# Retuned issue-order planner of the attention stage: look-ahead depth, priority biases and load timing

A Trainium2 kernel in raw Bass, reviewed for correctness before it was run.

## The reference

~~~python
import numpy as np
import jax
import jax.numpy as jnp
def _softmax(x, axis=-1):
    return jax.nn.softmax(x, axis=axis)
def _gelu(x):
    return jax.nn.gelu(x, approximate=True)
def _silu(x):
    return jax.nn.silu(x)
def _sigmoid(x):
    return jax.nn.sigmoid(x)
def _layernorm(x, axis=-1, eps=1e-05):
    m = jnp.mean(x, axis=axis, keepdims=True)
    v = jnp.var(x, axis=axis, keepdims=True)
    return (x - m) / jnp.sqrt(v + eps)
def _scatter_add(tgt, idx, src, axis=0):
    return tgt.at[idx].add(src)
def _segment_sum(src, seg, n):
    return jax.ops.segment_sum(src, seg, n)
kernel_name = 'mk_seq_preln_d1_jaxref_r4_5abbea'
def setup_inputs(seed: int=0):
    np.random.seed(seed)
    _w = jnp.asarray
    def _L0_attn_setup():
        import jax, jax.numpy as jnp
        import numpy as np
        import math
        B, T, C = (2, 512, 256)
        H, L = (16, 64)
        DH = C // H
        DHE = DH // 2
        THETA = 10000.0
        def _rope_cache(t, dim):
            inv_freq = 1.0 / THETA ** (jnp.arange(0, dim, 2, dtype=jnp.float32) / dim)
            freqs = jnp.arange(t, dtype=jnp.float32)[:, None] * inv_freq[None, :]
            emb = jnp.concatenate((freqs, freqs), axis=-1)
            return (jnp.cos(emb), jnp.sin(emb))
        def _apply_rope(x, cos, sin):
            x1 = x[..., 0::2]
            x2 = x[..., 1::2]
            rot = jnp.stack((-x2, x1), axis=-1).reshape(x.shape)
            return x * cos[None, None] + rot * sin[None, None]
        key = jax.random.key(seed)
        ks = jax.random.split(key, 10)
        s = 0.02
        return {'x': jax.random.normal(ks[0], (B, T, C), jnp.float32), 'Wq_down': jax.random.normal(ks[1], (C, H * L), jnp.float32) * s, 'Wk_down': jax.random.normal(ks[2], (C, H * L), jnp.float32) * s, 'Wv_down': jax.random.normal(ks[3], (C, H * L), jnp.float32) * s, 'Wq_up_c': jax.random.normal(ks[4], (L, DHE), jnp.float32) * s, 'Wq_up_e': jax.random.normal(ks[5], (L, DHE), jnp.float32) * s, 'Wk_up_c': jax.random.normal(ks[6], (L, DHE), jnp.float32) * s, 'Wk_up_e': jax.random.normal(ks[7], (L, DHE), jnp.float32) * s, 'Wv_up': jax.random.normal(ks[8], (L, DH), jnp.float32) * s, 'Wc': jax.random.normal(ks[9], (C, C), jnp.float32) * s}
    _L0_attn_in = _L0_attn_setup()
    def _L0_ffn_setup():
        import jax, jax.numpy as jnp
        import numpy as np
        HIDDEN = 256
        NUM_EXPERTS = 8
        TOP_K = 2
        B, S = (4, 256)
        key = jax.random.key(seed)
        ks = jax.random.split(key, 8)
        H, E = (HIDDEN, NUM_EXPERTS)
        sc = lambda fan_in: 1.0 / np.sqrt(fan_in)
        x = jax.random.normal(ks[0], (B, S, H), dtype=jnp.float32)
        Wr = jax.random.uniform(ks[1], (H, E), minval=-sc(H), maxval=sc(H), dtype=jnp.float32)
        br = jax.random.uniform(ks[2], (E,), minval=-sc(H), maxval=sc(H), dtype=jnp.float32)
        W1 = jax.random.uniform(ks[3], (E, H, 2 * H), minval=-sc(H), maxval=sc(H), dtype=jnp.float32)
        b1 = jax.random.uniform(ks[4], (E, 2 * H), minval=-sc(H), maxval=sc(H), dtype=jnp.float32)
        W2 = jax.random.uniform(ks[5], (E, 2 * H, H), minval=-sc(2 * H), maxval=sc(2 * H), dtype=jnp.float32)
        b2 = jax.random.uniform(ks[6], (E, H), minval=-sc(2 * H), maxval=sc(2 * H), dtype=jnp.float32)
        return {'x': x, 'Wr': Wr, 'br': br, 'W1': W1, 'b1': b1, 'W2': W2, 'b2': b2}
    _L0_ffn_in = _L0_ffn_setup()
    _d = {'L0_attn_x': _L0_attn_in['x'], 'L0_attn_Wq_down': _L0_attn_in['Wq_down'], 'L0_attn_Wk_down': _L0_attn_in['Wk_down'], 'L0_attn_Wv_down': _L0_attn_in['Wv_down'], 'L0_attn_Wq_up_c': _L0_attn_in['Wq_up_c'], 'L0_attn_Wq_up_e': _L0_attn_in['Wq_up_e'], 'L0_attn_Wk_up_c': _L0_attn_in['Wk_up_c'], 'L0_attn_Wk_up_e': _L0_attn_in['Wk_up_e'], 'L0_attn_Wv_up': _L0_attn_in['Wv_up'], 'L0_attn_Wc': _L0_attn_in['Wc'], 'L0_ffn_Wr': _L0_ffn_in['Wr'], 'L0_ffn_br': _L0_ffn_in['br'], 'L0_ffn_W1': _L0_ffn_in['W1'], 'L0_ffn_b1': _L0_ffn_in['b1'], 'L0_ffn_W2': _L0_ffn_in['W2'], 'L0_ffn_b2': _L0_ffn_in['b2']}
    _x0 = _d['L0_attn_x']
    _d['L0_attn_x'] = jax.random.normal(jax.random.fold_in(jax.random.key(seed), 1), (4, 2048, 256), dtype=_x0.dtype)
    del _x0
    return _d
def reference(L0_attn_x, L0_attn_Wq_down, L0_attn_Wk_down, L0_attn_Wv_down, L0_attn_Wq_up_c, L0_attn_Wq_up_e, L0_attn_Wk_up_c, L0_attn_Wk_up_e, L0_attn_Wv_up, L0_attn_Wc, L0_ffn_Wr, L0_ffn_br, L0_ffn_W1, L0_ffn_b1, L0_ffn_W2, L0_ffn_b2):
    def _L0_attn_ref(x, Wq_down, Wk_down, Wv_down, Wq_up_c, Wq_up_e, Wk_up_c, Wk_up_e, Wv_up, Wc):
        import jax, jax.numpy as jnp
        import numpy as np
        import math
        B, T, C = (2, 512, 256)
        H, L = (16, 64)
        DH = C // H
        DHE = DH // 2
        THETA = 10000.0
        def _rope_cache(t, dim):
            inv_freq = 1.0 / THETA ** (jnp.arange(0, dim, 2, dtype=jnp.float32) / dim)
            freqs = jnp.arange(t, dtype=jnp.float32)[:, None] * inv_freq[None, :]
            emb = jnp.concatenate((freqs, freqs), axis=-1)
            return (jnp.cos(emb), jnp.sin(emb))
        def _apply_rope(x, cos, sin):
            x1 = x[..., 0::2]
            x2 = x[..., 1::2]
            rot = jnp.stack((-x2, x1), axis=-1).reshape(x.shape)
            return x * cos[None, None] + rot * sin[None, None]
        b, t, c = x.shape
        q_lat = (x @ Wq_down).reshape(b, t, H, L)
        k_lat = (x @ Wk_down).reshape(b, t, H, L)
        v_lat = (x @ Wv_down).reshape(b, t, H, L)
        q_c = jnp.einsum('bthl,ld->bhtd', q_lat, Wq_up_c)
        q_e = jnp.einsum('bthl,ld->bhtd', q_lat, Wq_up_e)
        k_c = jnp.einsum('bthl,ld->bhtd', k_lat, Wk_up_c)
        k_e = jnp.einsum('bthl,ld->bhtd', k_lat, Wk_up_e)
        v = jnp.einsum('bthl,ld->bhtd', v_lat, Wv_up)
        cos, sin = _rope_cache(t, DHE)
        q = jnp.concatenate([q_c, _apply_rope(q_e, cos, sin)], axis=-1)
        k = jnp.concatenate([k_c, _apply_rope(k_e, cos, sin)], axis=-1)
        scale = 1.0 / math.sqrt(DH)
        scores = jnp.einsum('bhqd,bhkd->bhqk', q, k) * scale
        causal = jnp.tril(jnp.ones((t, t), dtype=bool))
        scores = jnp.where(causal[None, None], scores, -jnp.inf)
        att = jax.nn.softmax(scores, axis=-1)
        y = jnp.einsum('bhqk,bhkd->bhqd', att, v)
        y = y.transpose(0, 2, 1, 3).reshape(b, t, c)
        return y @ Wc
    def _L0_ffn_ref(x, Wr, br, W1, b1, W2, b2):
        import jax, jax.numpy as jnp
        import numpy as np
        HIDDEN = 256
        NUM_EXPERTS = 8
        TOP_K = 2
        B, S = (4, 256)
        B_, S_, H = x.shape
        xf = x.reshape(-1, H)
        logits = xf @ Wr + br
        topk_w, topk_idx = jax.lax.top_k(logits, TOP_K)
        topk_w = jax.nn.softmax(topk_w, axis=-1)
        gate = jnp.sum(jax.nn.one_hot(topk_idx, NUM_EXPERTS, dtype=xf.dtype) * topk_w[..., None], axis=1)
        h = jax.nn.relu(jnp.einsum('th,ehf->etf', xf, W1) + b1[:, None, :])
        y = jnp.einsum('etf,efh->eth', h, W2) + b2[:, None, :]
        out = jnp.einsum('te,eth->th', gate, y)
        return out.reshape(B_, S_, H)
    x = L0_attn_x
    x = x + _L0_attn_ref(_layernorm(x, axis=-1), L0_attn_Wq_down, L0_attn_Wk_down, L0_attn_Wv_down, L0_attn_Wq_up_c, L0_attn_Wq_up_e, L0_attn_Wk_up_c, L0_attn_Wk_up_e, L0_attn_Wv_up, L0_attn_Wc)
    x = x + _L0_ffn_ref(_layernorm(x, axis=-1), L0_ffn_Wr, L0_ffn_br, L0_ffn_W1, L0_ffn_b1, L0_ffn_W2, L0_ffn_b2)
    return x
_drawn_inputs = setup_inputs
def setup_inputs(seed=0):
    import zlib
    import numpy as np
    out = dict(_drawn_inputs(seed))
    spreads = {}
    factors = {'L0_attn_Wq_down': 8.0,
     'L0_attn_Wk_down': 8.0,
     'L0_attn_Wv_down': 8.0,
     'L0_attn_Wq_up_c': 8.0,
     'L0_attn_Wq_up_e': 8.0,
     'L0_attn_Wk_up_c': 8.0,
     'L0_attn_Wk_up_e': 8.0,
     'L0_attn_Wv_up': 8.0,
     'L0_attn_Wc': 8.0,
     'L0_ffn_b1': 39.026,
     'L0_ffn_b2': 21.235,
     'L0_ffn_br': 8.0,
     'L0_ffn_W1': 2.785}
    for name, (base, spread) in spreads.items():
        noise = np.random.default_rng([zlib.crc32(name.encode()), seed]).standard_normal(out[name].shape)
        drawn = base * np.exp(spread * noise) if base else spread * noise
        out[name] = jnp.asarray(drawn.astype(out[name].dtype))
    for name, factor in factors.items():
        out[name] = (out[name] * factor).astype(out[name].dtype)
    return out
~~~

## The kernel before

This version passed the check below.

Parts that the change does not touch are left out, as marked.

~~~python
from contextlib import ExitStack
import math
import concourse.bass as bass
from concourse import mybir
P = 128
B, T, C = 4, 2048, 256
H, L, DH = 16, 64, 16
DHE = DH // 2
E, F = 8, 512
EPS = 1e-5
TB = 512
TILES = TB // P
CH = T // TB
NB = B * CH
QT = T // P
CC = C // P
HP = H // 2
GH = 4
HG = H // GH
NG = B * HG
VW = DH + 1
PARTS = 2
PRIMED = 1
ALU = mybir.AluOpType
ACT = mybir.ActivationFunctionType
AX = mybir.AxisListType
# ... lines 27 to 30 left out
RSQRT_MAGIC = float(0x5F3759DF)
# ... lines 32 to 57 left out
LN_STEPS = 5 + 9
# ... lines 59 to 76 left out
def project(nc, x, downs, ups, rope_cos, rope_sin, parts_dram, v_dram):
    NDOWN = 3
    with ExitStack() as ctx:
        def sb(name, shape, dt):
            return ctx.enter_context(nc.sbuf_tensor(name, shape, dt))
        def sem(name):
            return ctx.enter_context(nc.semaphore(name))
        def bank(name):
            return ctx.enter_context(nc.psum_tensor(name, [P, 512], F32))
# ... lines 86 to 144 left out
        PROJ = [(0, 0), (1, 0), (0, 1), (1, 1)]
        block = ctx.enter_context(nc.Block())
        @block.sync
        def _(sp):
# ... lines 149 to 156 left out
            for m, halves in enumerate(ups):
                for half, w in enumerate(halves):
                    for h2 in range(2):
                        rows = slice(h2 * L, (h2 + 1) * L)
                        to = up[rows, m, half, h2, :] if m < 2 else up_v[rows, h2, :]
                        sp.dma_start(to, w).then_inc(ups_in, 16)
            def load_x(n, u):
# ... lines 164 to 250 left out
        def _(dve):
# ... lines 252 to 260 left out
            def normalise(n, u, k):
# ... lines 262 to 268 left out
                last.then_inc(xn_made, 1)
                if isinstance(n, int) and n == 0:
                    fold_low()
            def body(n, u, k, start_next):
                for a in range(CC):
                    dve.wait_ge(xt_hi_made, CC * n + a + 1)
                    nc.vector.tensor_tensor(out=xt_lo[:, u, a, :], in0=ps_t[a][:, :],
                                            in1=xt_hi[:, u, a, :].bitcast(F32),
                                            op=ALU.subtract).then_inc(xt_lo_made, 1)
                start_next()
                dve.wait_ge(turned_split, 2 * n + PRIMED)
                dve.sem_inc(dve_alone, 1)
                for i in range(2):
                    dve.wait_ge(raw_copied, 2 * n + i + 1 + PRIMED)
                    dve.sem_inc(dve_alone, 1)
                    nc.vector.stream_shuffle(swapped[:, i, :], raw[:, i, :],
                                             [j ^ H for j in range(32)]).then_inc(swap_made, 1)
                    nc.vector.tensor_tensor(out=turned[:, i, :], in0=raw[:, i, :],
                                            in1=cos[:, bass.ds(n % CH * TB, TB)],
                                            op=ALU.mult).then_inc(raw_read, 1)
                for i in range(2):
                    dve.wait_ge(part1_made, 4 * n + i + 1)
                    nc.vector.tensor_tensor(out=parts[:, u, i, 1, :], in0=ps_p[i][:, :],
                                            in1=parts[:, u, i, 0, :].bitcast(F32),
                                            op=ALU.subtract).then_inc(plain_made, 1)
                for i in range(2):
                    dve.wait_ge(raw_read, 2 * n + i + 1 + PRIMED)
                    dve.wait_ge(sine_made, 2 * n + i + 1)
                    nc.vector.tensor_tensor(out=turned[:, i, :], in0=turned[:, i, :],
                                            in1=swapped[:, i, :], op=ALU.add).then_inc(turned_made, 1)
            pipeline(dve, normalise, body)
        @block.tensor
        def _(pe):
            pe.sem_inc(xt_turned, PRIMED)
            pe.wait_ge(ident_made, 2)
            pe.wait_ge(downs_in, NDOWN * 16)
            for g in range(NDOWN * 4):
                if g >= 4:
                    pe.wait_ge(down_copied, g - 3)
                for s in range(2):
                    pair = 2 * (g % 4) + s
                    for a in range(CC):
                        at = s * C + a * P
                        last = nc.tensor.transpose(ps_p[g % 4][:, at:at + P],
                                                   down[:, g // 4, a, pair * P:(pair + 1) * P], ident[:, :])
                last.then_inc(down_turned, 1)
            pe.wait_ge(down_copied, NDOWN * 4)
            pe.wait_ge(ups_in, 5 * 2 * 16)
            for m in range(NDOWN):
                for a in range(CC):
                    for pair in range(HP):
                        to = ps_p[m][:, a * C:(a + 1) * C]
                        if m < 2:
                            to = to.rearrange("p (f j h) -> p f j h", f=2, j=DHE)[:, :, :, 2 * pair:2 * pair + 2]
                        else:
                            to = to[:, pair * 2 * DH:(pair + 1) * 2 * DH]
                        last = nc.tensor.matmul(to, down_t[:, m, pair, a * P:(a + 1) * P],
                                                up[:, m, :, :, :].rearrange("p f h j -> p f j h") if m < 2 else
                                                up_v[:, :, :].rearrange("p h d -> p (h d)"),
                                                start=(a == 0 and pair == 0), stop=(a == 1 and pair == HP - 1),
                                                skip_group_check=True)
                last.then_inc(folded, 1)
            pe.wait_ge(w_made, NDOWN)
            with pe.Fori(0, NB // 2) as k:
                for u in range(2):
                    n = 2 * k + u
                    pe.wait_ge(xn_made, n + 1)
                    pe.wait_ge(xt_lo_made, CC * n + PRIMED)
                    for a in range(CC):
                        for j in range(TILES):
                            last = nc.tensor.transpose(ps_t[a][:, j * P:(j + 1) * P],
                                                       xn[:, u, j, a * P:(a + 1) * P], ident[:, :])
                        last.then_inc(xt_turned, 1)
                    pe.wait_ge(xt_lo_made, CC * n + CC + PRIMED)
                    for i, (m, half) in enumerate(PROJ):
                        pe.wait_ge(plain_made if i < 2 else raw_copied, 2 * n + PRIMED)
                        for a in range(CC):
                            cols = slice(half * P, (half + 1) * P)
                            last = three_products(nc, ps_p[i][:, :],
                                                  (w_hi[:, m, a, cols], w_lo[:, m, a, cols]),
                                                  (xt_hi[:, u, a, :], xt_lo[:, u, a, :]), a == 0, a == CC - 1)
                        last.then_inc(projected, 1)
                    pe.wait_ge(v_copied, 2 * n + PRIMED)
                    for j in range(TILES):
                        for a in range(CC):
                            cols = slice(j * P, (j + 1) * P)
                            last = three_products(nc, ps_v[j // 2][:, (j % 2) * C:(j % 2 + 1) * C],
                                                  (xt_hi[:, u, a, cols], xt_lo[:, u, a, cols]),
                                                  (w_hi[:, 2, a, :], w_lo[:, 2, a, :]),
                                                  a == 0 and j % 2 == 0, a == CC - 1)
                        if j % 2:
                            last.then_inc(v_projected, 1)
STACK = 3 * DH
ROWS = STACK + PARTS
HALF_ROWS = 64
EARLY = 12
NEG = -3.0e38
SLOTS = 2
PROBS = 6
DEEP = 4
AHEAD = 2
HOLD = {"max": -180, "scores": -300, "sum": 0, "turn_out": 0}
STEP_LIST = [(w, c, kt) for w in range(NG) for c in range(CH) for kt in range((c + 1) * TILES)]
STEP_LOW = [max(0, kt - c * TILES) * P for _, c, kt in STEP_LIST]
NSTEP = len(STEP_LIST) // NG
def score_groups():
    pieces = [(s, h) for s in range(len(STEP_LIST)) for h in range(GH)]
    groups, at = [], 0
    while at < len(pieces):
        n = 2 if len(groups) % 2 == 0 else 1
        groups.append(pieces[at:at + n])
        at += n
    return groups
def piece_width(qt, kc):
    return TB if kc < qt // TILES else (qt % TILES + 1) * P
def max_list():
    turns = [(w, late) for w in range(NG) for late in (False, True)]
    out = []
    for i, (w, late) in enumerate(turns):
        tiles = range(EARLY, QT) if late else range(EARLY)
        pieces = [("max", w, qt, pair, kc) for qt in tiles for pair in range(2) for kc in range(qt // TILES + 1)]
        turn = [("turn_max",) + turns[i - 1]] if i else []
        out += pieces[:AHEAD] + turn + pieces[AHEAD:] + [("chain", w, late)]
    return out + [("turn_max",) + turns[-1]]
def attention_plan(groups, covers):
    maxes = max_list()
    clock = 2.4
    plan, mode, issued, tile_free = [], "rows", 0.0, [0.0, 0.0]
    vector = scalar = pool = 0.0
    taken, exp_end = [0.0] * SLOTS, [0.0] * 2
    outs, exp_done, masked, rows = [], [], {}, {}
    k = s = at = 0
    copied = chain_end = 0.0
    def columns(tile, width, ready):
        nonlocal issued
        start = max(tile_free[tile], ready + 127, issued)
        tile_free[tile], issued = start + max(width / clock, 110), start
        return tile_free[tile] + 159
    while k < len(groups) or s < len(STEP_LIST) or at < len(maxes) or outs:
        if at < len(maxes) and maxes[at][0] == "chain":
            vector = chain_end = max(taken[-1] + 30, vector - 85) + 354
            plan.append(maxes[at])
            at += 1
            continue
        ready = {}
        if at < len(maxes):
            ready["max"] = max(taken[-SLOTS], chain_end if maxes[at][0] == "turn_max" else 0.0) + 53
        if k < len(groups):
            newest = groups[k][-1][0]
            w, c, _ = STEP_LIST[newest]
            placed = rows.get((w, c == CH - 1))
            if newest < s + DEEP and placed is not None:
                ready["scores"] = max(exp_end[-2] + 53, placed)
        if s < len(STEP_LIST) and k > covers[s][-1]:
            ready["sum"] = max(exp_done[covers[s][-1]] + 53, masked.get(s, 0.0) + 60,
                               copied + 53 if STEP_LIST[s][2] == 0 else 0.0)
        if outs:
            ready["turn_out"] = max(outs[0][1], taken[-SLOTS]) + 53
        def mode_of(kind):
            if kind == "turn_out" or kind == "max" and maxes[at][0] == "turn_max":
                return "whole"
            return "columns" if kind == "sum" else "rows"
        def start_of(kind):
            m = mode_of(kind)
            drained = issued if m == mode == "rows" else max(tile_free)
            return max(drained + (100 if m != mode else 0), ready[kind] + (127 if m == "rows" else 60))
        hold = dict(HOLD, turn_out=-2000 if len(outs) > 1 else HOLD["turn_out"])
        kind = min(ready, key=lambda key: start_of(key) + hold[key])
        start, m = start_of(kind), mode_of(kind)
        if m != "rows" or mode != "rows":
            tile_free[:], issued = [start, start], start
        mode = m
        if kind == "max":
            e = maxes[at]
            at += 1
            plan.append(e)
            if e[0] == "turn_max":
                tile_free[:] = [start + 60, start + 60]
                vector = max(start + 260, vector - 85) + 543
                rows[e[1:]] = vector + 6500
            else:
                w = piece_width(e[2], e[4])
                end = max(columns(0, w, ready[kind]), columns(1, w, ready[kind]))
                vector = max(end + 42, vector - 85) + (2 * w * 1.049 + 148 if e[4] < e[2] // TILES else
                                                       2 * (w * 1.045 + 152) - 83)
            taken.append(vector)
        elif kind == "scores":
            plan.append(("scores", k))
            end = max(columns(h % 2, TB - STEP_LOW[step], ready[kind]) for step, h in groups[k])
            widths = [TB - STEP_LOW[step] for step, _ in groups[k]]
            for w in widths if len(set(widths)) > 1 else [sum(widths)]:
                scalar = max(end + 42, scalar - 108) + 0.834 * w + 170
            exp_end.append(scalar)
            exp_done.append(scalar)
            for step, h in groups[k]:
                if STEP_LIST[step][2] >= STEP_LIST[step][1] * TILES and h % 2:
                    pool = masked[step] = max(scalar + 60, pool) + 408
            k += 1
        elif kind == "sum":
            plan.append(("sum", s))
            end = start + 4 * (TB - STEP_LOW[s]) / clock + 28
            tile_free[:], issued = [end, end], end
            if STEP_LOW[s] == (TILES - 1) * P:
                scalar = copied = max(end + 217, scalar - 108) + 592
                outs.append((s // NSTEP * CH + STEP_LIST[s][1], copied))
            s += 1
        else:
            plan.append(("turn_out", outs.pop(0)[0]))
            tile_free[:], issued = [start + 430, start + 430], start + 430
            vector = max(start + 630, vector - 85) + 700
            taken.append(vector)
    return plan
def attend(nc, parts_dram, v_dram, minus_dram, y_dram):
    GROUPS = score_groups()
    NPIECE = len(STEP_LIST) * GH
    COVERS = [[0] * GH for _ in STEP_LIST]
    for k, g in enumerate(GROUPS):
        for s, h in g:
            COVERS[s][h] = k
    PLAN = attention_plan(GROUPS, COVERS)
    LOADS = 13
    DIAGS = [0]
    for s, (_, c, kt) in enumerate(STEP_LIST):
        DIAGS.append(DIAGS[-1] + (2 if kt >= c * TILES else 0))
    with ExitStack() as ctx:
        def sb(name, shape, dt):
            return ctx.enter_context(nc.sbuf_tensor(name, shape, dt))
        def sem(name):
            return ctx.enter_context(nc.semaphore(name))
        q_st = sb("q_st", [P, 2, 2, T], F32R)
        k_st = sb("k_st", [P, 2, 2, T], F32R)
        v_sb = sb("v_sb", [P, 2, QT, GH, VW], F32)
        prob = sb("prob", [P, PROBS * GH, TB], F32)
        out_sb = sb("out_sb", [P, CH, TB], F32)
        y_sb = sb("y_sb", [P, 2, TILES, GH, DH], F32)
        rec = sb("rec", [P, 2, TILES, GH], F32)
        ident = sb("ident2", [P, P], F32)
        causal = sb("causal", [P, TB], F32)
        junk = sb("junk", [P, SLOTS, 2, TB], F32)
        maxes = sb("maxes", [P, GH, QT, CH], F32)
        minus = sb("minus", [P, GH * EARLY], F32)
        minus_rows = sb("minus_rows", [GH * EARLY, PARTS, P], F32R)
        ps_s = [ctx.enter_context(nc.psum_tensor(f"ps_s{i}", [P, 2 - i, 512], F32)) for i in range(2)]
        ps_m = [ctx.enter_context(nc.psum_tensor(f"ps_m{i}", [P, 2, 512], F32)) for i in range(SLOTS)]
        ps_o = ctx.enter_context(nc.psum_tensor("ps_o", [P, 512], F32))
        ident_made = sem("ident_made2")
        causal_made = sem("causal_made")
        ones_made = sem("ones_made")
        maxes_clear = sem("maxes_clear")
        banks_clear = sem("banks_clear")
        loaded = [sem(f"loaded{u}") for u in range(2)]
        scores_made = sem("scores_made")
        exp_made = sem("exp_made")
        masked = sem("masked")
        summed = sem("summed")
        out_copied = sem("out_copied")
        y_stored = [sem(f"y_stored{i}") for i in range(2)]
        rec_made = sem("rec_made")
        piece_made = sem("piece_made")
        piece_taken = sem("piece_taken")
        minus_made = sem("minus_made")
        high_made = sem("high_made")
        rows_out = sem("rows_out")
        rows_in = sem("rows_in")
        parts_v = parts_dram.rearrange("t s f j (g pr par) n -> t s f j g pr par n", pr=2, par=2)
        block = ctx.enter_context(nc.Block())
        def plan_with_ring():
            ring = 0
            for e in PLAN:
                yield e, ring
                ring += e[0] in ("max", "turn_max", "turn_out")
        def turn_number(w, late):
            return 2 * w + (1 if late else 0)
        @block.sync
        def _(sp):
            def load(g):
                b, hg, u = g // HG, g % HG, g % 2
                for i, (of_q, of_k) in enumerate(((0, 0), (0, 1), (1, 0))):
                    for par in range(2):
                        rows = slice(par * HALF_ROWS + i * DH, par * HALF_ROWS + (i + 1) * DH)
                        for to, t, of in ((q_st, 0, of_q), (k_st, 1, of_k)):
                            sp.dma_start(to[rows, u, :, :].bitcast(F32),
                                         parts_v[t, of, :, :, hg:hg + 1, :, par, b * T:(b + 1) * T].rearrange(
                                             "f j g pr n -> (f j) (g pr) n")).then_inc(loaded[u], 16)
                sp.dma_start(v_sb[:, u, :, :, :].rearrange("p k h d -> p (k h d)"),
                             v_dram[hg, :, b * QT:(b + 1) * QT, :, :].rearrange("p k h d -> p (k h d)")
                             ).then_inc(loaded[u], 16)
            def place_minus(w, late):
                lo, n = (EARLY, QT - EARLY) if late else (0, EARLY)
                sp.dma_start(minus_dram[late][:, :, :, :].rearrange("s h k n -> (h k) s n"),
                             minus_rows[0:GH * n, :, :].bitcast(F32)).then_inc(rows_out, 16)
                sp.wait_ge(rows_out, 16 * (turn_number(w, late) + 1))
                from_v = minus_dram[late].rearrange("s (pr par) k n -> s pr par (k n)", par=2)
                for par in range(2):
                    rows = slice(par * HALF_ROWS + STACK, par * HALF_ROWS + ROWS)
                    sp.dma_start(q_st[rows, w % 2, :, lo * P:(lo + n) * P].bitcast(F32),
                                 from_v[:, :, par, :]).then_inc(rows_in, 16)
            sp.wait_ge(ones_made, 2)
            load(0)
            load(1)
            for e, ring in plan_with_ring():
                if e[0] == "turn_max":
                    sp.wait_ge(piece_taken, ring + 1)
                    place_minus(e[1], e[2])
                elif e[0] == "turn_out":
                    w, c = e[1] // CH, e[1] % CH
                    sp.wait_ge(piece_taken, ring + 1)
                    to = y_dram[(w // HG) * T + c * TB:(w // HG) * T + (c + 1) * TB,
                                (w % HG) * (GH * DH):(w % HG + 1) * (GH * DH)]
                    sp.dma_start(to.rearrange("(j p) n -> p j n", p=P),
                                 y_sb[:, c % 2, :, :, :].rearrange("p j h d -> p j (h d)")
                                 ).then_inc(y_stored[c % 2], 16)
                elif e[0] == "sum" and (e[1] + 1) % NSTEP == 0 and (e[1] + 1) // NSTEP + 1 < NG:
                    sp.wait_ge(summed, e[1] + 1)
                    load((e[1] + 1) // NSTEP + 1)
            for i in range(2):
                sp.wait_ge(y_stored[i], 16 * (NG * CH // 2))
        @block.gpsimd
        def _(pool):
            make_identity(nc, pool, ident, ident_made)
            nc.gpsimd.memset(maxes[:, :, :, :], NEG).then_inc(maxes_clear, 1)
            nc.gpsimd.memset(causal[:, :], 0.0).then_inc(causal_made, 1)
            pool.wait_ge(causal_made, 1)
# ... lines 592 to 596 left out
            for s, (_, c, kt) in enumerate(STEP_LIST):
# ... lines 598 to 600 left out
                for pair in range(2):
                    pool.wait_ge(exp_made, COVERS[s][2 * pair + 1] + 1)
                    at = (s % PROBS) * GH + 2 * pair
                    tile = prob[:, at:at + 2, r * P:(r + 1) * P]
                    nc.gpsimd.affine_select(out=tile, in_=tile, compare_op=ALU.is_ge, fill=0.0, base=0,
                                            pattern=[[0, 2], [1, P]], channel_multiplier=-1).then_inc(masked, 1)
        @block.scalar
        def _(act):
            for e in PLAN:
                if e[0] == "scores":
                    k = e[1]
                    bank = ps_s[k % 2]
# ... lines 613 to 615 left out
                    act.wait_ge(scores_made, k + 1)
                    at = (GROUPS[k][0][0] % PROBS) * GH + GROUPS[k][0][1]
                    lows = [STEP_LOW[s] for s, _ in GROUPS[k]]
                    if len(lows) == 2 and lows[0] != lows[1]:
                        for i, lo in enumerate(lows):
                            last_exp = nc.scalar.activation(prob[:, at + i, lo:TB], bank[:, i, lo:TB], ACT.Exp,
                                                            scale=DH ** -0.5)
                    else:
                        n, lo = len(lows), lows[0]
                        last_exp = nc.scalar.activation(prob[:, at:at + n, lo:TB], bank[:, 0:n, lo:TB], ACT.Exp,
                                                        scale=DH ** -0.5)
                    last_exp.then_inc(exp_made, 1)
                elif e[0] == "sum" and STEP_LOW[e[1]] == (TILES - 1) * P:
                    act.wait_ge(summed, e[1] + 1)
                    nc.scalar.copy(out_sb[:, STEP_LIST[e[1]][1], :], ps_o[:, :]).then_inc(out_copied, 1)
        @block.vector
        def _(dve):
# ... lines 633 to 636 left out
            def take(e, slot):
                _, _, qt, pair, kc = e
                bank = ps_m[slot]
                if kc < qt // TILES:
                    return nc.vector.tensor_reduce(maxes[:, 2 * pair:2 * pair + 2, qt, kc], bank[:, :, :], AX.X,
                                                   ALU.max)
                w = piece_width(qt, kc)
                for i in range(2):
                    last = nc.vector.tensor_tensor_reduce(junk[:, slot, i, 0:w], bank[:, i, 0:w],
                                                          causal[:, TB - w:TB], 1.0, NEG, ALU.add, ALU.max,
                                                          maxes[:, 2 * pair + i, qt, kc:kc + 1])
                return last
            for e, ring in plan_with_ring():
                slot = ring % SLOTS
                if e[0] == "max":
                    dve.wait_ge(piece_made, ring + 1)
                    take(e, slot).then_inc(piece_taken, 1)
                elif e[0] == "chain":
                    lo, n = (EARLY, QT - EARLY) if e[2] else (0, EARLY)
                    m = minus[:, 0:GH * n].rearrange("p (h n) -> p h n", h=GH)
                    dve.wait_ge(piece_taken, ring)
                    nc.vector.tensor_reduce(m, maxes[:, :, lo:lo + n, :], AX.X, ALU.max,
                                            negate=True).then_inc(minus_made, 1)
                elif e[0] == "turn_max":
                    j = turn_number(e[1], e[2])
                    n = GH * (QT - EARLY if e[2] else EARLY)
                    bank = ps_m[slot]
                    dve.wait_ge(piece_made, ring + 1)
# ... lines 665 to 668 left out
                    nc.vector.tensor_tensor(out=minus_rows[0:n, 1, :], in0=bank[0:n, 0, 0:P],
                                            in1=minus_rows[0:n, 0, :].bitcast(F32),
                                            op=ALU.subtract).then_inc(piece_taken, 1)
                elif e[0] == "turn_out":
                    c, made = e[1] % 2, e[1] // 2
                    src = ps_m[slot][:, 0, :].rearrange("p (j h d) -> p j h d", j=TILES, h=GH)
# ... lines 675 to 683 left out
        def _(pe):
# ... lines 685 to 690 left out
            for e, ring in plan_with_ring():
                slot = ring % SLOTS
                if e[0] == "scores":
                    k = e[1]
                    w, c, _ = STEP_LIST[GROUPS[k][-1][0]]
# ... lines 696 to 708 left out
                    mm.then_inc(scores_made, 1)
                elif e[0] == "sum":
                    s = e[1]
                    w, c, kt = STEP_LIST[s]
                    r = kt - c * TILES
                    lo = STEP_LOW[s]
                    if kt == 0 and w + c > 0:
                        pe.wait_ge(out_copied, CH * w + c)
                    pe.wait_ge(exp_made, COVERS[s][GH - 1] + 1)
# ... lines 718 to 723 left out
                    mm.then_inc(summed, 1)
                else:
                    if e[0] == "chain":
                        continue
                    if ring >= SLOTS:
                        pe.wait_ge(piece_taken, ring - SLOTS + 1)
                    if e[0] == "max":
                        _, w, qt, pair, kc = e
                        if w + 1 > loads_seen:
                            pe.wait_ge(loaded[w % 2], LOADS * 16 * (w // 2 + 1))
                            loads_seen = w + 1
                        wide = piece_width(qt, kc)
                        for i in range(2):
                            mm = nc.tensor.matmul(ps_m[slot][:, i, 0:wide],
                                                  q_st[half(i, STACK), w % 2, pair, qt * P:(qt + 1) * P],
                                                  k_st[half(i, STACK), w % 2, pair, kc * TB:kc * TB + wide],
                                                  start=True, stop=True)
                    elif e[0] == "turn_max":
                        n = GH * (QT - EARLY if e[2] else EARLY)
                        pe.wait_ge(minus_made, turn_number(e[1], e[2]) + 1)
                        mm = nc.tensor.transpose(ps_m[slot][0:n, 0, 0:P], minus[:, 0:n], ident[:, :])
                    else:
                        pe.wait_ge(out_copied, e[1] + 1)
                        for j in range(TILES):
# ... lines 748 to 750 left out
WCH = 512
W_PER_LOOP = 2
TOP = 2
SLOT_TILES = TOP * B * T // P + E
CLEAR = 8
def mix(nc, x, y_dram, wc, wr, br, w1, w2, w_sb, logits, xn_dram, x1_dram, xs_dram):
    w_hi, w_lo = w_sb
    with ExitStack() as ctx:
        def sb(name, shape, dt):
            return ctx.enter_context(nc.sbuf_tensor(name, shape, dt))
        def sem(name):
            return ctx.enter_context(nc.semaphore(name))
        def bank(name):
            return ctx.enter_context(nc.psum_tensor(name, [P, 512], F32))
# ... lines 765 to 921 left out
        def _(dve):
            NSTEP = LN_STEPS
            dve.sem_inc(logits_made, PRIMED)
            dve.sem_inc(x1_made, PRIMED)
            def first(n, u, k):
                steps = Steps(dve, dve_step, n * NSTEP)
                dve.wait_ge(y_loaded[u], 32 * (k + 1))
                for i in range(2):
# ... lines 930 to 948 left out
        def _(pe):
# ... lines 950 to 957 left out
            def first(n, u, k):
# ... lines 959 to 964 left out
                for j in range(TILES):
                    for a in range(CC):
                        last = nc.tensor.matmul(ps_x[j // 2][:, (j % 2) * C:(j % 2 + 1) * C],
                                                yt[:, 0, a, j * P:(j + 1) * P], wc_sb[:, a, :],
                                                start=(j % 2 == 0 and a == 0), stop=(a == CC - 1),
                                                skip_group_check=True)
                    if j % 2:
# ... lines 972 to 990 left out
def dispatch(nc, logits, tile_numbers, slots, shares, expert_of, xn_dram, xs_dram):
    NT = NB * TILES
    with ExitStack() as ctx:
        def sb(name, shape, dt=F32):
            return ctx.enter_context(nc.sbuf_tensor(name, shape, dt))
        def sem(name):
            return ctx.enter_context(nc.semaphore(name))
# ... lines 998 to 1020 left out
        ps = ctx.enter_context(nc.psum_tensor("ps_counts", [P, 512], F32))
# ... lines 1022 to 1035 left out
        SCATTERS = 16 * TOP * TILES
# ... lines 1037 to 1078 left out
        def _(dve):
# ... lines 1080 to 1086 left out
            for i in range(TOP):
                values = logits if i == 0 else rest
                steps.done(nc.vector.tensor_reduce(best[i][:, :], values[:, :, :], AX.X, ALU.max))
                steps.done(tt(out=score[:, :, :], in0=values[:, :, :],
# ... lines 1091 to 1104 left out
            steps.done(tt(out=chosen[:, :, :], in0=hot[0][:, :, :], in1=hot[1][:, :, :], op=ALU.add))
            old, at = chosen, 0
            d = 1
            while d < NT:
                new = running[at]
                nc.vector.tensor_copy(new[:, 0:d, :], old[:, 0:d, :])
                steps.done(tt(out=new[:, d:NT, :], in0=old[:, d:NT, :], in1=old[:, 0:NT - d, :], op=ALU.add))
                old, at, d = new, 1 - at, 2 * d
            nc.vector.tensor_copy(counts[:, :], old[:, NT - 1, :]).then_inc(counts_made, 1)
            dve.wait_ge(counts_made, 1)
# ... lines 1115 to 1118 left out
            steps.done(nc.vector.tensor_copy(tiles[:, :], total_i[:, :]))
            end, at, d = tiles, 0, 1
            while d < E:
                new = ends[at]
                nc.vector.tensor_copy(new[:, 0:d], end[:, 0:d])
                steps.done(tt(out=new[:, d:E], in0=end[:, d:E], in1=end[:, 0:E - d], op=ALU.add))
                end, at, d = new, 1 - at, 2 * d
            steps.done(tt(out=base[:, :], in0=end[:, :], in1=tiles[:, :], op=ALU.subtract))
            steps.done(nc.vector.scalar_tensor_tensor(out=base[:, :], in0=base[:, :], scalar=float(P),
                                                      in1=ps[:, 0:E], op0=ALU.mult, op1=ALU.add))
# ... lines 1129 to 1146 left out
            steps.done(tt(out=passed[:, :, :], in0=numbers[:, :].unsqueeze(2).broadcast_to(table),
                          in1=end[:, :].unsqueeze(1).broadcast_to(table), op=ALU.is_ge))
            steps.done(nc.vector.tensor_reduce(expert[:, :], passed[:, :, :], AX.X, ALU.add))
            steps.done(ts(clipped[:, 0:SLOT_TILES], expert[:, :], float(E - 1), None, ALU.min))
# ... lines 1151 to 1155 left out
def experts(nc, w_sb, expert_of, b1, b2, xs_dram, ys_dram):
    w_hi, w_lo = w_sb
    FO = F // P
    HALF = NB // 2 * W_PER_LOOP
    with ExitStack() as ctx:
        def sb(name, shape, dt=F32):
            return ctx.enter_context(nc.sbuf_tensor(name, shape, dt))
        def sem(name):
            return ctx.enter_context(nc.semaphore(name))
        def banks(name):
            return [ctx.enter_context(nc.psum_tensor(f"{name}{i}", [P, 512], F32)) for i in range(2)]
# ... lines 1167 to 1197 left out
        LAST = SLOT_TILES - 1
# ... lines 1199 to 1204 left out
        def experts_at(eng, s):
            if eng is not nc.tensor and eng is not nc.vector:
                return [None] * 3
            word = eng.value_load(expert_of[0:1, bass.ds(s, 1)], min_val=0, max_val=E ** 3 - 1)
# ... lines 1209 to 1358 left out
def combine(nc, slots, shares, ys_dram, x1_dram, out):
    with ExitStack() as ctx:
        def sb(name, shape, dt=F32):
            return ctx.enter_context(nc.sbuf_tensor(name, shape, dt))
        def sem(name):
            return ctx.enter_context(nc.semaphore(name))
# ... lines 1365 to 1378 left out
        GATHERS = 16 * TOP * TILES
# ... lines 1380 to 1442 left out
def transformer_block(nc, w, out):
    parts_dram = nc.dram_tensor("parts_dram", (2, PARTS, 2, DHE, H, B * T), F32).ap()
    v_dram = nc.dram_tensor("v_dram", (HG, P, B * T // P, GH, VW), F32).ap()
    minus_dram = [nc.dram_tensor(f"minus_dram{late}", (PARTS, GH, n, P), F32).ap()
                  for late, n in enumerate((EARLY, QT - EARLY))]
    y_dram = nc.dram_tensor("y_dram", (B * T, C), F32).ap()
# ... lines 1449 to 1452 left out
    xn_dram, x1_dram = (nc.dram_tensor(name, (B * T, C), F32).ap() for name in ("xn_dram", "x1_dram"))
    xs_dram, ys_dram = (nc.dram_tensor(name, (SLOT_TILES * P, C), F32).ap() for name in ("xs_dram", "ys_dram"))
    with ExitStack() as ctx:
        w_sb = [ctx.enter_context(nc.sbuf_tensor(f"experts_{half}", [P, 2 * E * F * C // (P * WCH), WCH], F32R))
                for half in ("hi", "lo")]
        logits = ctx.enter_context(nc.sbuf_tensor("logits", [P, NB * TILES, E], F32))
        slots = ctx.enter_context(nc.sbuf_tensor("slots", [P, TOP, NB * TILES], I32))
        shares = [ctx.enter_context(nc.sbuf_tensor(f"shares{i}", [P, NB * TILES], F32)) for i in range(TOP)]
        expert_of = ctx.enter_context(nc.sbuf_tensor("expert_of", [P, SLOT_TILES], I32))
# ... lines 1462 to 1466 left out
_INS = ["L0_attn_x", "L0_attn_Wq_down", "L0_attn_Wk_down", "L0_attn_Wv_down", "L0_attn_Wq_up_c",
        "L0_attn_Wq_up_e", "L0_attn_Wk_up_c", "L0_attn_Wk_up_e", "L0_attn_Wv_up", "L0_attn_Wc",
        "L0_ffn_Wr", "L0_ffn_br", "L0_ffn_W1", "L0_ffn_b1", "L0_ffn_W2", "L0_ffn_b2"]
def kernel(**inputs):
# ... lines 1471 to 1480 left out
    arrays["tile_numbers"] = np.tile(np.arange(SLOT_TILES, dtype=np.float32), (P, 1))
    args = {name: nc.dram_tensor(f"in_{name}", a.shape, mybir.dt.from_np(a.dtype), kind="ExternalInput").ap()
            for name, a in arrays.items()}
    out = nc.dram_tensor("out_0", (B, T, C), F32, kind="ExternalOutput").ap()
# ... lines 1485 to 1488 left out
~~~

## The change

The attention stage runs every engine but GpSimd from one static order, `PLAN`, which a small cost model builds in `attention_plan`. The change refits that model. Scores may run at most three steps ahead of the weighted sums, the priority biases in `HOLD` are adjusted, and row-max pieces of a wave become eligible only once that wave's Q, K and V are modelled as loaded. The load is taken to land 25 µs after the last sum of the wave that used the same slot, so the tensor engine should stop stalling on maxes whose operands are still in transit.

~~~diff
--- before.py
+++ after.py
@@ -364,11 +364,11 @@
 EARLY = 12
 NEG = -3.0e38
 SLOTS = 2
 PROBS = 6
-DEEP = 4
+DEEP = 3
 AHEAD = 2
-HOLD = {"max": -180, "scores": -300, "sum": 0, "turn_out": 0}
+HOLD = {"max": -382, "scores": -435, "sum": 0, "turn_out": 139}
 STEP_LIST = [(w, c, kt) for w in range(NG) for c in range(CH) for kt in range((c + 1) * TILES)]
 STEP_LOW = [max(0, kt - c * TILES) * P for _, c, kt in STEP_LIST]
 NSTEP = len(STEP_LIST) // NG
 def score_groups():
@@ -398,8 +398,9 @@
     taken, exp_end = [0.0] * SLOTS, [0.0] * 2
     outs, exp_done, masked, rows = [], [], {}, {}
     k = s = at = 0
     copied = chain_end = 0.0
+    loaded = {0: 0.0, 1: 0.0}
     def columns(tile, width, ready):
         nonlocal issued
         start = max(tile_free[tile], ready + 127, issued)
         tile_free[tile], issued = start + max(width / clock, 110), start
@@ -410,10 +411,10 @@
             plan.append(maxes[at])
             at += 1
             continue
         ready = {}
-        if at < len(maxes):
-            ready["max"] = max(taken[-SLOTS], chain_end if maxes[at][0] == "turn_max" else 0.0) + 53
+        if at < len(maxes) and (maxes[at][0] == "turn_max" or maxes[at][1] in loaded):
+            ready["max"] = max(taken[-SLOTS], chain_end if maxes[at][0] == "turn_max" else loaded[maxes[at][1]]) + 53
         if k < len(groups):
             newest = groups[k][-1][0]
             w, c, _ = STEP_LIST[newest]
             placed = rows.get((w, c == CH - 1))
@@ -471,8 +472,10 @@
             if STEP_LOW[s] == (TILES - 1) * P:
                 scalar = copied = max(end + 217, scalar - 108) + 592
                 outs.append((s // NSTEP * CH + STEP_LIST[s][1], copied))
             s += 1
+            if s % NSTEP == 0:
+                loaded[s // NSTEP + 1] = end + 25000
         else:
             plan.append(("turn_out", outs.pop(0)[0]))
             tile_free[:], issued = [start + 430, start + 430], start + 430
             vector = max(start + 630, vector - 85) + 700
~~~

## The check

The check is the build for the chip, then a run in the instruction-level simulator with its race detector on. The run must end, and the outputs must be finite and agree with the reference within bounds. The ways it can end:

A. it passes
B. a data race: two accesses to the same memory (SBUF, PSUM or DRAM) that nothing orders, a PSUM bank conflict among them
C. a semaphore race: a wait that different increments can meet, or an increment or clear that is not ordered with a wait and can change what the wait sees
D. deadlock or hang: instructions wait on each other for ever, whether the build finds the cycle, the simulator stops, or the run times out
E. NaN or inf turns up in an output or on the way
F. wrong values: finite, but they differ from the reference by more than the check allows
G. a read of memory that was never written or still holds another tile's data, or an access out of bounds
H. the build refuses the kernel: no space, an operand or instruction that the hardware rules do not allow, or a check of the builder such as low-precision accumulation
I. the chip stops the program with an error

## The review, before the run

Only `attention_plan` and its constants change. Four of the five engine programs walk the same `PLAN`; GpSimd's goes through `STEP_LIST`. The questions are whether the planner still terminates, whether every wait points to an earlier plan element, and whether any buffer relied on the old order.

**Planner termination.** `min(ready, ...)` fails on an empty dictionary.
- `NSTEP` is 40. After the last sum of wave w, `s // NSTEP + 1` is w+2, the wave SP loads there (`load((e[1] + 1) // NSTEP + 1)`). Waves 0 and 1 are seeded.
- Suppose maxes stop at the first piece of wave w+1 while wave w-1 is unfinished. `turn_max` of (w-1, late) and (w, early) are already placed, because each follows only `AHEAD` = 2 pieces of the next turn.
- So all scores of w-1 are eligible. So is a group straddling into w, such as pieces 159 and 160. Wave w-1 then finishes and opens the gate.
- `turn_max` and chain entries are not gated, and `loaded[...]` is indexed only for "max".

**DEEP = 3.** Sum s needs groups through `covers[s][-1]`, whose newest step is at most s+1. That is below s+3, so no stall arises. The `prob` ring has 6 steps, so a shorter look-ahead only tightens its reuse.

**Loads.** PE waits `loaded[w % 2]` for `LOADS * 16 * (w // 2 + 1)`; 3·2·2+1 = 13 DMAs matches `LOADS`. That load is now always issued at an earlier plan element, so in-order PE cannot block on a load behind its own later sum. When SP overwrites the slot after `summed`, all maxes and scores of the old wave precede that sum.

**Deadlock.** Sums follow their exps and masks, scores follow their placed rows, and `turn_out` follows its copy. Ring reuse waits on `piece_taken` two elements back, and SP waits on its own or earlier elements. No cycle appears.

**`minus_dram` and `rows_in`.** This place deserves the least trust. `place_minus` never waits on `rows_in`; checked here is whether PE has waited for the previous turn before the next `turn_max`.
- Late rows to the next wave's late rows: `turn_max(w+1, late)` follows two pieces of w+2, gated on all sums of w. The order is strict.
- Early to late of one wave: two gated pieces of w+1 must pass first, 25 modelled µs after w-1 ends. Scores of w start in that gap or earlier.
- Late of w to early of w+1: the first chunk-3 scores of w come roughly 45–60 µs after w-1 ends. `turn_max(w+1, early)` comes at about 25 + 51 µs or later, since 48 pieces cost about 51 µs of vector time.
- Wave 0 has no gate: chunk 3 starts near 105–120 µs and `turn_max(1, early)` near 144 µs. The order holds with tens of µs, and the gate only delays maxes in steady state.

**`out_sb`.** The ACT copy does not wait explicitly for the transposes of the previous wave's same chunk. It relies on `turn_out` being planned within four chunks. The idle bias of 139 delays it slightly, but a second pending output switches it to -2000, which outranks a max at -382. Depth 4 is enough, and `summed` orders PE's earlier reads before the copy.

**Banks and vector buffers.** `ps_s` uses 3 banks, `ps_m` 4 and `ps_o` 1, eight in all. Reuse of `ps_s` and `ps_m` is guarded by ring or group number, whatever the order. `junk` is ordered by the ring handshake. `maxes`, `minus` and the chain keep the fixed order of `max_list`. `y_sb` and `rec` alternate by chunk in unchanged code, which is partly elided.

**Numerics and operands.** Sums still run in step order, so accumulation into `ps_o` from kt = 0 is the same. No shape, dtype, partition start or allocation changes. Nothing newly read is unwritten, because scores still require placed rows.

Chances: A 0.91, B 0.03, C 0.02, D 0.02, E 0.003, F 0.007, G 0.003, H 0.005, I 0.002.

Forecast: A.

## The result

The version passed the check. It also gave the right result on a Trainium2 chip.

## An earlier try

An earlier version of this change deadlocked:

~~~text
DeadlockException: Deadlock detected!
simulate(): machine quiescent with 27 timeline(s) still parked — deadlock:
  core 0 I-10041: parked on SemWait { wait: SyncWait { sync_type: semaphore, id: 150, ant_name: Some("piece_made"), wait_mode: sem_ge_imm, wait_value: Some(768), wait_reg: None }, receive_overhead_ns: 7 }
  core 0 I-10042: parked on DeviceAcquire { device: Engine { engine: DVE, component: WAIT_STAGE }, role: OTHER, parts: DeviceParts { mask: 65535, mode: 0 } }
  core 0 I-10044: parked on DeviceAcquire { device: Engine { engine: DVE, component: WAIT_STAGE }, role: OTHER, parts: DeviceParts { mask: 65535, mode: 0 } }
  core 0 I-10046: parked on DeviceAcquire { device: Engine { engine: DVE, component: WAIT_STAGE }, role: OTHER, parts: DeviceParts { mask: 65535, mode: 0 } }
  core 0 I-1437: parked on SemWait { wait: SyncWait { sync_type: semaphore, id: 145, ant_name: Some("summed"), wait_mode: sem_ge_imm, wait_value: Some(320), wait_reg: None }, receive_overhead_ns: 0 }
  core 0 I-17975: parked on DeviceAcquire { device: Engine { engine: PE, component: WAIT_STAGE }, role: OTHER, parts: DeviceParts { mask: 65535, mode: 0 } }
[cut]
~~~

From that version to this one:

~~~diff
--- before.py
+++ after.py
@@ -393,32 +393,33 @@
 def attention_plan(groups, covers):
     maxes = max_list()
     clock = 2.4
     plan, mode, issued, tile_free = [], "rows", 0.0, [0.0, 0.0]
     vector = scalar = pool = 0.0
     taken, exp_end = [0.0] * SLOTS, [0.0] * 2
     outs, exp_done, masked, rows = [], [], {}, {}
     k = s = at = 0
     copied = chain_end = 0.0
+    loaded = {0: 0.0, 1: 0.0}
     def columns(tile, width, ready):
         nonlocal issued
         start = max(tile_free[tile], ready + 127, issued)
         tile_free[tile], issued = start + max(width / clock, 110), start
         return tile_free[tile] + 159
     while k < len(groups) or s < len(STEP_LIST) or at < len(maxes) or outs:
         if at < len(maxes) and maxes[at][0] == "chain":
             vector = chain_end = max(taken[-1] + 30, vector - 85) + 354
             plan.append(maxes[at])
             at += 1
             continue
         ready = {}
-        if at < len(maxes):
-            ready["max"] = max(taken[-SLOTS], chain_end if maxes[at][0] == "turn_max" else 0.0) + 53
+        if at < len(maxes) and (maxes[at][0] == "turn_max" or maxes[at][1] in loaded):
+            ready["max"] = max(taken[-SLOTS], chain_end if maxes[at][0] == "turn_max" else loaded[maxes[at][1]]) + 53
         if k < len(groups):
             newest = groups[k][-1][0]
             w, c, _ = STEP_LIST[newest]
             placed = rows.get((w, c == CH - 1))
             if newest < s + DEEP and placed is not None:
                 ready["scores"] = max(exp_end[-2] + 53, placed)
         if s < len(STEP_LIST) and k > covers[s][-1]:
             ready["sum"] = max(exp_done[covers[s][-1]] + 53, masked.get(s, 0.0) + 60,
                                copied + 53 if STEP_LIST[s][2] == 0 else 0.0)
@@ -466,18 +467,20 @@
             k += 1
         elif kind == "sum":
             plan.append(("sum", s))
             end = start + 4 * (TB - STEP_LOW[s]) / clock + 28
             tile_free[:], issued = [end, end], end
             if STEP_LOW[s] == (TILES - 1) * P:
                 scalar = copied = max(end + 217, scalar - 108) + 592
                 outs.append((s // NSTEP * CH + STEP_LIST[s][1], copied))
             s += 1
+            if s % NSTEP == 0:
+                loaded[s // NSTEP + 1] = end + 25000
         else:
             plan.append(("turn_out", outs.pop(0)[0]))
             tile_free[:], issued = [start + 430, start + 430], start + 430
             vector = max(start + 630, vector - 85) + 700
             taken.append(vector)
     return plan
 def attend(nc, parts_dram, v_dram, minus_dram, y_dram):
     GROUPS = score_groups()
     NPIECE = len(STEP_LIST) * GH
~~~

## Which parts matter

Each of these was run through the same check:

- the change without its part at lines 368 to 370 (from `DEEP = 4`) of the kernel before: passed the check
- the change without its part at lines 414 to 415 (from `if at < len(maxes):`) of the kernel before: deadlocked ("DeadlockException: Deadlock detected! / simulate(): machine quiescent with 27 timeline(s) still parked — deadlock: /   core 0 I-10041: parked on SemWait { wait: SyncWait { sync_type: semaphore, id: 150, ant_name: Some("piece_made"), wait_mode: sem_ge_imm, wait_value: Some(768), wait_reg: None }, receive_overhead_ns: 7 }")

## Why

The fault to avoid is a cycle through the tensor engine's own instruction order, and the runs support this reading. With the new constants and no gate the kernel deadlocked. Leaving only the gate at lines 414 to 415 out of the change gave the same message, as far as it is printed. With the gate and the old constants it passed.

**The cycle in code order.** SP issues wave w+2's loads only after `sp.wait_ge(summed, e[1] + 1)` at the last sum of wave w. PE, at the first max of a wave, runs `pe.wait_ge(loaded[w % 2], LOADS * 16 * (w // 2 + 1))`. If `PLAN` places the first max of wave w+2 before the last sum of wave w, the waiter is the earlier instruction on PE. The instruction that would release it, through SP, is a later one on the same in-order PE.

**The numbers fit.** A wave has 80 max pieces: 48 early and 32 late. Before wave 9's first piece there are 9·80 = 720 maxes and 17 `turn_max` entries, which is 737. With 30 `turn_out` entries planned before it, that piece has ring 767, and DVE waits for `piece_made` 768, the printed value. The parked `summed` wait of 320 is the end of wave 7 (8·40), after which SP calls `load(9)`. PE would need 13·16·5 = 1040 on `loaded[1]`, while waves 1, 3, 5 and 7 supply 832.

The PE wait itself is not visible, because the list is cut. Both SP and ACT wait for `summed` 320 in the code, and the message does not say which one is I-1437.

**What closes it.** `maxes[at][1] in loaded` keeps a max out of `ready` until its wave has a key. The key is written at `if s % NSTEP == 0:` after `s += 1`, so finishing wave w opens w+2, the wave SP loads there. The membership test is what forbids this cycle. The value `end + 25000` shifts the modelled times, and so the order of what is eligible, but not that rule. A default of 0.0 for a missing key, in place of the test, would make the early max eligible again (not run).

**Why the gate does not starve the planner.** Waves 0 and 1 are seeded, and `turn_max` is exempt. The late `turn_max` of wave w-1 needs two pieces of wave w, and wave w opens when wave w-2 ends. Opening each wave one wave later would leave that `turn_max` unplaced, so chunk 3 of w-1 would never be eligible and `min(ready, ...)` would meet an empty dictionary (not run).

**Rings and banks.** `ps_m` reuse waits for `piece_taken` at `ring - SLOTS + 1` in any order. `prob` has six steps, and `DEEP = 3` lets scores run less far ahead of the sums than before. Sums keep step order, so the sums into `ps_o` keep their order.

**`minus_dram`.** `place_minus` does not wait on `rows_in` before the next turn. For the late rows of every wave but the last, the gate gives a strict order: `turn_max(w+1, late)` follows pieces of w+2, and those follow all sums of w. The last wave's late `turn_max` closes `max_list` and follows no pieces of a next wave. For it, for the early rows and for the shared count, the order rests on DVE's `dve.wait_ge(rows_in, 32 * j)` at each later `turn_max`, which SP follows through `piece_taken`. `PLAN` is fixed at build time, and the race detector passed this plan.

**Not settled.** `DEEP` and `HOLD` were only reverted together, so the runs do not show which of them moves wave 9's max ahead of sum 319. The old constants without the gate passed, so that plan avoided the cycle, but no line of that version forbade it. No timing is shown, so the 25000 estimate is neither confirmed nor refuted.

## On a chip

The version also gave the right result on a Trainium2 chip, so little is left open. The program order on PE cannot differ there, since the code fixes `PLAN` at build time. Real load times and costs can differ from the planner's numbers, but the semaphore waits cover a late load: the DMA page of the Trainium skill says data has landed once the full increment has arrived, and PE waits for the full total of 13 DMAs per load.

## The review in hindsight

The forecast was right. The deciding step was: "That load is now always issued at an earlier plan element, so in-order PE cannot block on a load behind its own later sum." The review had matched the planner's key to the wave that SP really loads, and this sentence named the cycle that the ungated version's message fits. The check of the straddling group and the two leading pieces closed the opposite risk, that the gate starves the planner.

One real weakness is the weight given to the gate. The stated intent presents it as removing stalls, and the review never asks what the new constants would do without it. The run without it shows that the kernel then does not end.

A second is the `minus_dram` part for the early rows. It rests on estimates such as "about 51 µs of vector time" and not on the wait that gives the order, DVE's for `rows_in`. For the late rows, "The order is strict" also leaves out the last wave, whose `turn_max` has no later pieces before it. The review did call `minus_dram` the least trusted place, and the pass covers this plan only.

## What to carry to other kernels

When a cost model chooses a static issue order, check each in-order engine for a wait whose release depends on one of that engine's later instructions; such a rule belongs in the planner as an eligibility test and should not depend on tuned weights. Here two sets of constants built, one passed without the test and the other deadlocked. When such a test is added, check that its key names the resource that is really released at that point, and that what stays eligible can still make progress until the test opens.
